# A change to a kernel

A Trainium2 kernel in raw Bass. Each change is traced through the code before it is run; then its result is given, and at the end why.

## The inputs

The reference program's inputs, by name, type and shape:

~~~text
L0_attn_x: float32 [4, 2048, 256]
L0_attn_in_proj_w: float32 [256, 768]
L0_attn_in_proj_b: float32 [768]
L0_attn_out_proj_w: float32 [256, 256]
L0_attn_out_proj_b: float32 [256]
L0_attn_freqs: float32 [2, 3]
L0_attn_mlp_w1: float32 [2, 7, 64]
L0_attn_mlp_b1: float32 [2, 64]
L0_attn_mlp_w2: float32 [2, 64, 64]
L0_attn_mlp_b2: float32 [2, 64]
L0_attn_mlp_w3: float32 [2, 64, 256]
L0_attn_mlp_b3: float32 [2, 256]
L0_attn_decay: float32 [2, 256]
L0_attn_conv_w: float32 [2, 3, 1, 256]
L0_attn_conv_b: float32 [2, 256]
L0_attn_gate_w: float32 [2, 256, 256]
L0_attn_gate_b: float32 [2, 256]
L0_ffn_fast_b: float32 [16, 16]
L0_ffn_w_fc: float32 [1024, 256]
L0_ffn_w_proj: float32 [256, 1024]
L0_ffn_u: float32 [1024, 16]
L0_ffn_v: float32 [16, 256]
L0_ffn_gate: float32 []
~~~

## The kernel

This version passes the check below. Parts that the changes do not touch are left out, as marked.

~~~python
from contextlib import ExitStack
import concourse.bass as bass
from concourse import mybir
F32 = mybir.dt.float32
F32R = mybir.dt.float32r
I32 = mybir.dt.int32
ALU = mybir.AluOpType
ACT = mybir.ActivationFunctionType
AX = mybir.AxisListType
P = 128
B, L, D = 4, 2048, 256
KT = D // P
HID, RANK = 1024, 16
HT = HID // P
ORDERS, FO, EMB = 2, 64, 3
CH = 512
TT = CH // P
CPB = L // CH
NCH = B * CPB
NA = L // P
BW = 64
SIDES = P // BW
SLOTS_V = D // SIDES
TB = CH // BW
NB = L // BW
PADDED = BW - 1 + L
NEAR = 5
# ... lines 28 to 31 left out
GC = 8
PAIR = GC // SIDES // SIDES
GROUPS = ORDERS * D // GC
GPI = D // GC // (NCH // ORDERS)
ITERS = NCH // ORDERS
# ... lines 37 to 39 left out
SLOTS = 4
TIME_ROW = 64
def setup_stage(nc, hbm, ident, bv_row, flag, V, GC1, Wv, Win, Wgate, eps, half, load_first, norm, weff):
    (in_w, in_b, out_b, freqs, w1, b1, w2, b2, w3, b3, decay, gate_w, fast_b, w_fc, w_proj, u, v, gate,
     filters, fc_hi, fc_lo, proj_t, scales) = hbm
    with ExitStack() as ctx:
        def sb(name, shape, dt=F32):
            return ctx.enter_context(nc.sbuf_tensor(name, shape, dt))
        def sem(name):
            return ctx.enter_context(nc.semaphore(name))
        Vf = V[:, :, :, :].rearrange("p n a c -> p (n a c)")
        Gf = GC1[:, :, :, :].rearrange("p n a c -> p (n a c)")
# ... lines 52 to 113 left out
        ctx.enter_context(nc.allow_non_contiguous_dma(reason="a few small vectors, one value a partition"))
        block = ctx.enter_context(nc.Block())
        @block.sync
        def _(sp):
# ... lines 118 to 137 left out
            for o in range(ORDERS):
                rows = slice(o * FO, (o + 1) * FO)
# ... lines 140 to 151 left out
            rows = filters.rearrange("(w p) j -> p w j", p=P)
# ... lines 153 to 177 left out
        def _(pool):
            pool.iota(jint, [[1, L]], base=0, channel_multiplier=0).then_inc(iota_ready, 1)
            pool.iota(prow[:, :], [[0, 1]], base=0, channel_multiplier=1).then_inc(iota_ready, 1)
            pool.memset(ident[:, :], 0.0).then_inc(ident_zero, 1)
            pool.wait_ge(ident_zero, 1)
            pool.affine_select(out=ident[:, :], in_=ident[:, :], compare_op=ALU.not_equal, fill=1.0, base=0,
                               pattern=[[-1, P]], channel_multiplier=1).then_inc(ident_ready, 1)
            pool.memset(eps[:, :], 1e-5).then_inc(eps_ready, 1)
            pool.memset(half[:, :], -0.5).then_inc(eps_ready, 1)
            pool.wait_ge(eps_ready, 2)
            rstd(pool, 0, True)
            normalise(pool, 0, 0)
        @block.vector
        def _(dve):
# ... lines 192 to 220 left out
            def ternary(nat, tern, sc, th, m, width):
# ... lines 222 to 228 left out
                for i in range(m):
                    last = dve.scalar_tensor_tensor(out=tern[:, i, :], in0=nat[:, i, :], scalar=th[:, i:i + 1],
# ... lines 231 to 234 left out
            for i in range(HT):
                last = dve.scalar_tensor_tensor(out=fc_tern[:, i, :], in0=fc_tern[:, i, :], scalar=fsc[:, i:i + 1],
                                                in1=ps[:, 4 + i // 2, (i % 2) * D:(i % 2 + 1) * D], op0=ALU.mult, op1=ALU.add)
            last.then_inc(tern_ready, 1)
            def filter_tile(w):
# ... lines 240 to 245 left out
                for i, (first, end) in enumerate(((MID_FROM, FAR_FROM), (FAR_FROM, L))):
                    part = hT[:, w, L - end:L - first] if w < KT else hT[:, w, first:end]
# ... lines 248 to 277 left out
        def _(act):
# ... lines 279 to 305 left out
        def _(pe):
# ... lines 307 to 357 left out
def wait_alone(eng, sem, value, passed):
    eng.wait_ge(sem, value)
    eng.sem_inc(passed, 1)
def split_mm(pe, out, w, x, start, stop, **more):
    pe.matmul(out, w[0], x[0], start=start, stop=False, **more)
    pe.matmul(out, w[1], x[0], start=False, stop=False, **more)
    return pe.matmul(out, w[0], x[1], start=False, stop=stop, **more)
def norm_steps(xt, norms, eps, half, x_loaded, stat_done, aggr_done, rstd_step, xn_ready, dve_passed, pool_passed):
    stats, mv, ve, rs, nt = norms[:, :, 0:6], norms[:, :, 6:8], norms[:, :, 8], norms[:, :, 9], norms[:, :, 10]
    def statistics(dve, c, c0, first=False):
# ... lines 368 to 375 left out
    def rstd(pool, c, first=False):
# ... lines 377 to 400 left out
def project_stage(nc, x, xnT_hbm, gc2_hbm, ident, bv_row, V, GC1, Wv, Win, Wgate, eps, xt, x_loaded, xn_ready, norm, taps, bias_in, gc2_saved, xn, xcs, load_ahead):
    with ExitStack() as ctx:
        def sb(name, shape, dt=F32):
            return ctx.enter_context(nc.sbuf_tensor(name, shape, dt))
        def sem(name):
            return ctx.enter_context(nc.semaphore(name))
# ... lines 407 to 413 left out
        pT = ctx.enter_context(nc.psum_tensor("pT", [P, KT, CH], F32))
        pn = ctx.enter_context(nc.psum_tensor("pn", [P, TB, SLOTS_V], F32))
        pc = ctx.enter_context(nc.psum_tensor("pc", [P, 4, CH], F32))
        sp_passed = sem("sp_passed")
# ... lines 418 to 432 left out
        ctx.enter_context(nc.allow_non_contiguous_dma(reason="a few small vectors, one value a partition"))
        block = ctx.enter_context(nc.Block())
# ... lines 435 to 446 left out
        def blocks(row):
            return row.rearrange("p (b j) -> p b j", j=BW)
        def mixed(c):
            return xc_blocks[:, :, c, :] if c < KT else blocks(xc[:, c, :])
# ... lines 451 to 456 left out
        def _(sp):
            sp.sem_inc(gc2_saved, 16)
            def load_x(c, c0):
                sp.dma_start(xt[c0 % 2][:, :, :], x_tile(x, c)).then_inc(x_loaded[c0 % 2], 16)
            def step(s, s0):
                front, ahead, back = has(s0)
                if s0 + 3 < NCH:
                    wait_alone(sp, xT_mm, s + 2, sp_passed)
                    load_x(s + 3, s0 + 3)
                if ahead:
                    for part, done in ((0, xn_hi_done), (1, xn_split)):
                        wait_alone(sp, done, s + 2, sp_passed)
                        sp.dma_start(xnT_hbm[part, bass.ds(s + 1, 1)].rearrange("c p k t -> (c p) k t"),
                                     xn[part][:, :, :].bitcast(F32)).then_inc(xn_saved[part], 16)
                if s0 == NCH:
                    sp.wait_ge(xT_mm, NCH)
                    sp.wait_ge(v_mm, NCH)
                    sp.wait_ge(ctrl_mm, 4 * NCH)
                    for part in range(2):
                        sp.wait_ge(xn_saved[part], 16 * NCH)
                    load_ahead[0](sp)
                if back:
                    wait_alone(sp, gc_done, 4 * s + 4, sp_passed)
                    sp.dma_start(gc2_hbm[bass.ds(s - 1, 1)].rearrange("c p k t -> (c p) k t"), xc[:, KT:2 * KT, :]).then_inc(gc2_saved, 16)
            steps(sp, step)
        @block.gpsimd
        def _(pool):
            def step(s, s0):
                if s0 + 2 < NCH:
                    rstd(pool, s + 2)
                    normalise(pool, s + 2, s0 + 2)
            steps(pool, step)
            pool.wait_ge(gate_mm, 4 * NCH + KT)
            pool.wait_ge(xn_saved[0], 16 * NCH)
            pool.wait_ge(xn_saved[1], 16 * NCH)
            load_ahead[1](pool)
        @block.vector
        def _(dve):
# ... lines 495 to 497 left out
            def step(s, s0):
                front, ahead, back = has(s0)
                par, k = s0 % 2, s0 % 4
                def halo(c):
                    near, far, inner_far, inner_near = (0, CH + 1, CH, 1) if c >= KT else (CH + 1, 0, 1, CH)
# ... lines 503 to 518 left out
                def low(c):
                    if back:
                        dve.wait_ge(xc_hi_done, 4 * s - 4 + c + 1)
                        dve.tensor_tensor(blocks(xcs[c // KT][1][:, c % KT, :]), mixed(c), blocks(xcs[c // KT][0][:, c % KT, :].bitcast(F32)),
                                          ALU.subtract).then_inc(xc_split, 1)
                def gated(c):
                    dve.wait_ge(gate_done, 4 * s - 4 + c + 1)
                    dve.tensor_tensor(mixed(c), blocks(pc[:, c, :]), mixed(c), ALU.mult).then_inc(gc_done, 1)
# ... lines 527 to 563 left out
        def _(act):
            act.activation(table[:, :], eps[:, 0:1], ACT.Sigmoid)
            act.wait_ge(bias_in, 16 * 11)
            def step(s, s0):
# ... lines 568 to 578 left out
                def high(c):
                    if back:
                        act.wait_ge(xc_ready, 4 * s + c + 1)
                        act.activation(blocks(xcs[c // KT][0][:, c % KT, :]), mixed(c), ACT.Copy).then_inc(xc_hi_done, 1)
# ... lines 583 to 617 left out
                if back:
# ... lines 619 to 622 left out
                    act.activation(GC1[:, bass.ds(batch(act, s - 1, s0 - 1), 1), TB * pk:TB * pk + TB, :].rearrange("p n a c -> p (n a) c"),
                                   pn[:, :, :], ACT.Copy).then_inc(gc1_stored, 1)
            steps(act, step)
        @block.tensor
        def _(pe):
            pe.sem_inc(gate_mm, 4)
            pe.sem_inc(gcT_mm, 1)
            Wv_sides = Wv[:, :, :].rearrange("p k (h s c) -> p k h s c", h=KT, s=SIDES)
            def step(s, s0):
                front, ahead, back = has(s0)
                if front:
                    pe.wait_ge(xn_split, s + 1)
                    for c in range(4):
                        if s0 >= 1:
                            pe.wait_ge(gc_done, 4 * s - 4 + c + 1)
                        for k in range(KT):
                            ws = slice(c * P, (c + 1) * P)
# ... lines 640 to 652 left out
                def gates(o):
                    pe.wait_ge(xc_split, 4 * s - 4 + KT * o + KT)
                    for co in range(KT):
                        c = KT * o + co
                        if front:
                            pe.wait_ge(ctrl_copied, 4 * s + c + 1)
                        else:
                            pe.wait_ge(gc_done, 4 * s - 4 + c + 1)
                        for k in range(KT):
                            ws = slice(co * P, (co + 1) * P)
                            last = split_mm(pe, pc[:, c, :], (Wgate[0][:, KT * o + k, ws], Wgate[1][:, KT * o + k, ws]),
                                            (xcs[o][0][:, k, :], xcs[o][1][:, k, :]), k == 0, k == KT - 1)
                        last.then_inc(gate_mm, 1)
# ... lines 666 to 676 left out
                if back:
                    gates(1)
# ... lines 679 to 681 left out
                    else:
                        pe.wait_ge(gc1_stored, s)
                    for i in range(TB):
                        last = pe.transpose(pn[:, TB - 1 - i, :], xc_blocks[:, i, :, :].rearrange("p k j -> p (k j)"), ident[:, :])
                    last.then_inc(gcT_mm, 1)
            steps(pe, step)
def lags(order, A0, count):
# ... lines 689 to 695 stand in the diff
        def sem(name):
            return ctx.enter_context(nc.semaphore(name))
        wproj = sb("wproj", [P, HT, D], F32R)
        Tmid = [sb(f"Tmid{i}", [P, SIDES * PAIR, MID * BW]) for i in range(2)]
        vwin = [sb(f"vwin{i}", [P, SIDES, PAIR, B, NB]) for i in range(2)]
        srow = sb("srow", [P, D])
        xb = sb("xb", [P, TT, D])
        bo_row = sb("bo_row", [P, D])
        r = [sb(f"r{i}", [P, CH]) for i in range(2)]
# ... lines 705 to 711 stand in the diff
        group_mm, window_done = sem("group_mm"), sem("window_done")
        far_loaded, far_used = sem("far_loaded"), sem("far_used")
        y_out = sem("y_out")
        mid_loaded = [sem(f"mid_loaded{i}") for i in range(2)]
        xb_loaded, xb_biased = sem("xb_loaded"), sem("xb_biased")
        scaled = sem("scaled")
        xf_ready = sem("xf_ready")
        fc_mm = sem("fc_mm")
        relu_done = sem("relu_done")
# ... lines 721 to 735 stand in the diff
            for i in range(2):
                sp.sem_inc(mid_loaded[i], 16 * SIDES)
            tail = sp.value_load(flag[0:1, 0:1], min_val=0, max_val=1)
            def loads(order, far):
                def body(m, it, first):
                    for g in range(GPI):
# ... lines 742 to 747 stand in the diff
                        middle = sp.value_load(flag[0:1, bass.ds(G + 1, 1)], min_val=0, max_val=1)
                        with sp.If(middle > 0):
                            load(Tmid[g % 2], NEAR, MID, mid_loaded[g % 2])
                        with sp.Else():
                            wait_alone(sp, mid_loaded[g % 2], it * (GPI * 8 * SIDES) + (g // 2 + 1) * (16 * SIDES), sp_passed)
                            sp.sem_inc(mid_loaded[g % 2], 16 * SIDES)
                        if far:
                            wait_alone(sp, group_mm, G + 2, sp_passed)
# ... lines 756 to 771 stand in the diff
            def load_xn(c, i):
                load_tokens(pool, c, i)
            def load_xb(it, first=False):
                if not first:
                    wait_alone(pool, xf_saved, it * 16, pool_passed)
                pool.dma_start(xb[:, :, :], x_tiles[bass.ds(it, 1)].rearrange("c p i d -> (c p) i d")).then_inc(xb_loaded, 16)
                wait_alone(pool, xb_loaded, it * 16 + 16, pool_passed)
                pool.tensor_tensor(xb[:, :, :], xb[:, :, :], bo_row[:, :].unsqueeze(1).broadcast_to([P, TT, D]), ALU.add).then_inc(xb_biased, 1)
            def save_xf(it):
                wait_alone(pool, xf_ready, it + 2, pool_passed)
                pool.dma_start(xf_hbm[bass.ds(it, 1)].rearrange("c p i d -> (c p) i d"), xb[:, :, :]).then_inc(xf_saved, 16)
            pool.dma_start(bo_row[:, :], bass.AP(out_b.tensor, 0, [[0, P], [1, D]])).then_inc(bo_in, 16)
            pool.dma_start(srow[:, :], bass.AP(scales.tensor, 0, [[0, P], [1, D]])).then_inc(srow_in, 16)
            pool.wait_ge(xn_loaded, 32)
# ... lines 786 to 788 left out
            with pool.Fori(0, NCH // 2 - 1) as pair:
                for i in range(2):
                    c = pair * 2 + (1 + i)
                    wait_alone(pool, fc_mm, c * HT + HT, pool_passed)
                    wait_alone(pool, xn_loaded, c * 32 + 32, pool_passed)
                    load_xn(c + 1, i)
                    save_xf(c - 1)
                    load_xb(c)
# ... lines 797 to 807 stand in the diff
                dve.tensor_tensor(pp[:, :, :], pp[:, :, :], srow[:, :].unsqueeze(1).broadcast_to([P, TT, D]), ALU.mult).then_inc(scaled, 1)
            def add(it):
                dve.wait_ge(scaled, it + 1)
                dve.wait_ge(xb_biased, it + 1)
                dve.tensor_tensor(xb[:, :, :], pp[:, :, :], xb[:, :, :], ALU.add).then_inc(xf_ready, 1)
            def square(it, m):
                j = m % 2
                dve.wait_ge(relu_done, it * HT + (m + 3))
                dve.tensor_tensor(r[j][:, :], r[j][:, :], r[j][:, :], ALU.mult).then_inc(sq_done, 1)
            def low(it, m):
# ... lines 818 to 824 stand in the diff
                    out = Vs[:, :, bass.ds(channels(m, g), PAIR), :]
                    y = py[g % 2][:, :, 0:PAIR, :, :].rearrange("p r l n a -> p r l (n a)")
                    dve.wait_ge(group_mm, G + 3)
                    if order == 0:
                        dve.tensor_tensor(out, y, Gs[:, :, bass.ds(channels(m, g), PAIR), :], ALU.mult).then_inc(y_out, 1)
                    else:
                        dve.tensor_copy(out, y).then_inc(y_out, 1)
                    square(it, 2 * g)
                    if closing:
                        scale(it - 1)
                    low(it, 2 * g)
# ... lines 836 to 846 stand in the diff
            act.sem_inc(relu_done, 2)
            def window(order, m, it, g):
                G = it * GPI + g
                act.wait_ge(group_mm, G + 1)
                if order:
                    act.wait_ge(y_out, G - GROUPS // ORDERS + 3)
                act.activation(vwin[g % 2][:, :, :, :, :].rearrange("p b l n a -> p b l (n a)"),
                               Vs[:, :, bass.ds(channels(m, g), PAIR), :], ACT.Copy).then_inc(window_done, 1)
            def activate(it, m):
# ... lines 856 to 862 stand in the diff
            def body(order, m, it, last):
                for g in range(GPI):
                    if g < GPI - 1:
                        window(order, m, it, g + 1)
                    elif not last:
                        window(order, m + 1, it + 1, 0)
# ... lines 869 to 880 stand in the diff
            pe.sem_inc(proj_mm, 2)
            pe.sem_inc(xf_ready, 1)
            tail = pe.value_load(flag[0:1, 0:1], min_val=0, max_val=1)
            def fc(it, m, even, passed=None):
                if m == 0:
                    pe.wait_ge(w_in[0], 16)
                    pe.wait_ge(w_in[1], 16)
                    pe.wait_ge(xn_loaded, it * 32 + 32)
                pe.wait_ge(relu_done, it * HT + (m + 1))
# ... lines 890 to 896 stand in the diff
            def proj(it, m, passed=None):
                pe.wait_ge(r_split, it * HT + (m + 3))
                if m == 0:
                    pe.wait_ge(w_in[2], 16)
                    pe.wait_ge(xf_ready, it + 1)
                for i in range(TT):
                    for n, part in enumerate((r_hi, r_lo)):
                        last = pe.matmul(pp[:, i, :], part[m % 2][:, i * P:(i + 1) * P], wproj[:, m, :],
                                         start=(m == 0 and n == 0 and i % 2 == 0), stop=(m == HT - 1 and n == 1),
                                         skip_group_check=True)
                        if i == n == 0 and passed is not None:
                            last.then_inc(passed, 1)
                last.then_inc(proj_mm, 1)
            def mixed(order, far):
                def body(m, it, first):
                    for g in range(GPI):
                        G = it * GPI + g
                        def conv(tile, l, A0, count):
                            for A in range(A0, A0 + count):
                                j = A - A0 if order else A0 + count - 1 - A
                                for side in range(SIDES):
                                    rows = slice(side * BW, (side + 1) * BW)
# ... lines 919 to 924 left out
                        pe.wait_ge(y_out, G + 1)
                        pe.wait_ge(window_done, G + 1)
                        wait_alone(pe, T_loaded[g % 2], it * (GPI * 8 * SIDES) + (g // 2 + 1) * (16 * SIDES), pe_passed)
# ... lines 928 to 930 left out
                        if late:
                            proj(*late[0])
                        fc(it, 2 * g, m % 2)
                        middle = pe.value_load(flag[0:1, bass.ds(G + 1, 1)], min_val=0, max_val=1)
                        with pe.If(middle > 0):
                            wait_alone(pe, mid_loaded[g % 2], it * (GPI * 8 * SIDES) + (g // 2 + 2) * (16 * SIDES), pe_passed)
                            for l in range(PAIR):
                                conv(Tmid[g % 2], l, NEAR, MID)
                        for j in range(FARS if far else 0):
                            wait_alone(pe, far_loaded, G * (16 * SIDES * FARS) + 16 * SIDES * (j + 1), pe_passed)
                            for l in range(PAIR):
                                last = conv(T[1 - g % 2], l, NEAR + MID + NEAR * j, NEAR)
                            last.then_inc(far_used, 1)
                        if late:
# ... lines 945 to 1059 stand in the diff
                for t in range(TB):
                    last = pe.transpose(pT[i][:, t, :, :].rearrange("p k j -> p (k j)"), V[:, c // CPB, (c % CPB) * TB + t, :], ident[:, :])
                last.then_inc(yT_mm, 1)
            def projected(c, j):
                i = j % 2
                pe.wait_ge(yg_split, c + 1)
                pe.wait_ge(out_ready, c + 1)
                for t in range(TT):
                    ts = slice(t * P, (t + 1) * P)
                    for k in range(KT):
# ... lines 1070 to 1083 stand in the diff
    fc_hi = nc.dram_tensor("fc_hi", [P, KT, HID], F32).ap()
    fc_lo = nc.dram_tensor("fc_lo", [P, KT, HID], F32).ap()
    proj_t = nc.dram_tensor("proj_t", [P, HT, D], F32).ap()
    xnT_hbm = nc.dram_tensor("xnT_hbm", [2, NCH, P, KT, CH], F32).ap()
    gc2_hbm = nc.dram_tensor("gc2_hbm", [NCH, P, KT, CH], F32).ap()
    scales = nc.dram_tensor("scales", [1, D], F32).ap()
    xf_hbm = nc.dram_tensor("xf_hbm", [NCH, P, TT, D], F32).ap()
    with ExitStack() as ctx:
        def sb(name, shape, dt=F32):
            return ctx.enter_context(nc.sbuf_tensor(name, shape, dt))
        ident = sb("ident", [P, P])
        bv_row = sb("bv_row", [P, SLOTS_V])
        flag = sb("flag", [1, 1 + GROUPS], I32)
        eps, half = sb("eps", [P, TT]), sb("half", [P, TT])
        V = sb("V", [P, B, NB, SLOTS_V])
        GC1 = sb("GC1", [P, B, NB, SLOTS_V])
        lead = sb("lead", [P, 2 * SIDES * PAIR * NEAR * BW])
        split_a = sb("split_a", [P, 2, KT * CH], F32R)
        split_b = sb("split_b", [P, 2, KT * CH], F32R)
        xm = sb("tokens", [P, 2, 2, KT, CH], F32R)
        T = [lead[:, i * SIDES * PAIR * NEAR * BW:(i + 1) * SIDES * PAIR * NEAR * BW].rearrange("p (c j) -> p c j", c=SIDES * PAIR) for i in range(2)]
        wfc = [half_.rearrange("p (k h) -> p k h", k=KT) for half_ in (split_a[:, :, :].rearrange("p s (k c) -> p (s k c)", k=KT), split_b[:, :, :].rearrange("p s (k c) -> p (s k c)", k=KT))]
        T_loaded = [ctx.enter_context(nc.semaphore(f"T_loaded{i}")) for i in range(2)]
        w_in = [ctx.enter_context(nc.semaphore(n)) for n in ("fc_hi_in", "fc_lo_in", "down_in")]
        xn_loaded = ctx.enter_context(nc.semaphore("xn_loaded"))
        gc2_saved = ctx.enter_context(nc.semaphore("gc2_saved"))
        with ExitStack() as weights:
# ... lines 1111 to 1115 left out
            Wgate = [weights.enter_context(nc.sbuf_tensor(f"wgate_{part}", [P, ORDERS * KT, D], F32R)) for part in ("hi", "lo")]
# ... lines 1117 to 1120 left out
            x_loaded = [weights.enter_context(nc.semaphore(f"x_loaded{i}")) for i in range(2)]
            stat_done, aggr_done, rstd_step, xn_ready = (weights.enter_context(nc.semaphore(n)) for n in ("stat_done", "aggr_done", "rstd_step", "xn_ready"))
            dve_passed, pool_passed = (weights.enter_context(nc.semaphore(n)) for n in ("dve_norm_passed", "pool_norm_passed"))
            norm = norm_steps(xt, norms, eps, half, x_loaded, stat_done, aggr_done, rstd_step, xn_ready, dve_passed, pool_passed)
            bias_in = weights.enter_context(nc.semaphore("bias_in"))
            hankel = bass.AP(filters.tensor, 0, [[1, BW], [PADDED, ORDERS * D], [1, L]])
            def load_T(sp, buf, order, channel, A0, count, s):
                at = lags(order, A0, count)
                for side in range(SIDES):
                    row = channel * SIDES + (order * D + side * SLOTS_V)
                    sp.dma_start(buf[side * BW:(side + 1) * BW], hankel[:, bass.ds(row, SIDES * PAIR), at:at + count * BW]).then_inc(s, 16)
            def load_tokens(eng, c, i):
                for part in range(2):
                    eng.dma_start(xm[:, i, part, :, :].bitcast(F32), xnT_hbm[part, bass.ds(c, 1)].rearrange("c p k t -> (c p) k t")).then_inc(xn_loaded, 16)
            def load_leading(sp):
                load_T(sp, T[0], 0, 0, 0, NEAR, T_loaded[0])
                for i, src in enumerate((fc_hi, fc_lo)):
                    sp.dma_start(wfc[i].bitcast(F32), src).then_inc(w_in[i], 16)
            def load_first_tokens(pool):
                load_tokens(pool, 0, 0)
            def load_first(sp):
# ... lines 1142 to 1144 left out
                for o in range(ORDERS):
# ... lines 1146 to 1148 left out
                    sp.dma_start(taps[:, cs, 4], conv_b[o, :].rearrange("(c p) -> p c", p=P)).then_inc(bias_in, 16)
                    sp.dma_start(taps[:, cs, 5], gate_b[o, :].rearrange("(c p) -> p c", p=P)).then_inc(bias_in, 16)
            setup_stage(nc, hbm, ident, bv_row, flag, V, GC1, Wv, Win, Wgate, eps, half, load_first, norm,
                        [xm[:, i, :, :, :].rearrange("p s k t -> p (s k t)").rearrange("p (k h) -> p k h", k=KT) for i in range(2)])
            project_stage(nc, x, xnT_hbm, gc2_hbm, ident, bv_row, V, GC1, Wv, Win, Wgate, eps, xt, x_loaded, xn_ready, norm, taps, bias_in, gc2_saved, xn, xcs,
                          (load_leading, load_first_tokens))
        Gf = GC1[:, :, :, :].rearrange("p n a c -> p (n a c)")
        slot = KT * CH
# ... lines 1157 to 1162 stand in the diff
        def load_gates(sp, c, j):
            saved = gc2_hbm[bass.ds(c, 1)].rearrange("c (s p) k t -> (c k) p s t", s=SIDES)
            for k in range(KT):
                sp.dma_start(gc2[j][k * BW:(k + 1) * BW], saved[k]).then_inc(gc2_loaded[j], 16)
        def load_sum(sp, c, j):
            sp.dma_start(xf[j], xf_hbm[bass.ds(c, 1)].rearrange("c p i d -> (c p) i d")).then_inc(xf_loaded[j], 16)
        def load_output(sp):
            sp.wait_ge(gc2_saved, 16 * NCH + 16)
            for k in range(KT):
                sp.dma_start(wo[k * BW:(k + 1) * BW], out_w.rearrange("(k s p) c -> k p s c", k=KT, s=SIDES)[k]).then_inc(wo_in, 16)
            for j in range(SLOTS):
# ... lines 1174 to 1181 stand in the diff
        "ffn_u", "ffn_v", "ffn_gate"]
def kernel(**inputs):
    import numpy as _np
    import concourse.bacc as _bacc
    from concourse import mybir as _mybir
    from concourse.bass_utils import run_bass_kernel_spmd as _run
    nc = _bacc.Bacc("TRN2", target_bir_lowering=False, num_devices=1)
    arrays, args = {}, []
    for name in _INS:
        a = _np.ascontiguousarray(inputs["L0_" + name])
        arrays[f"in_{name}"] = a
        args.append(nc.dram_tensor(f"in_{name}", a.shape, _mybir.dt.from_np(a.dtype), kind="ExternalInput").ap())
# ... lines 1194 to 1197 left out
~~~

## The check

Each version is built for the chip and then run in the instruction-level simulator with its race detector on. The run must end, and the outputs must be finite and agree with the reference within bounds. A version can fail by a data race, a semaphore race, a deadlock, NaN or inf, wrong values, a read of memory that it has not written, or a refusal by the build. The simulator fills memory that was never written with NaN and refuses most reads of bytes that still belong to an earlier tile.

## Change 1, to the kernel above

~~~diff
--- before.py
+++ after.py
@@ -689,7 +689,8 @@
     return BW * (NB - A0 - count) if order == 0 else BW * A0
 def channels(m, g):
     return m * (GPI * PAIR) + g * PAIR
-def mix_stage(nc, load_output, xf_saved, gc2_saved, x, filters, fc_hi, fc_lo, proj_t, xnT_hbm, xf_hbm, out_b, scales, flag, V, GC1, T, wfc, xm, T_loaded, w_in, xn_loaded, load_T, load_tokens):
+def mix_stage(nc, load_output, xf_saved, gc2_saved, x, filters, fc_hi, fc_lo, proj_t, xnT_hbm, xf_hbm, out_b, scales, flag, V, GC1, T, wfc, xm, split, T_loaded, w_in, xn_loaded, load_T, load_tokens,
+              out, load_gates, load_sum, ident, gc2, xf, wo, yg, gc2_loaded, xf_loaded, wo_in):
     with ExitStack() as ctx:
         def sb(name, shape, dt=F32):
             return ctx.enter_context(nc.sbuf_tensor(name, shape, dt))
@@ -705,7 +706,7 @@
         r_hi = [sb(f"r_hi{i}", [P, CH], F32R) for i in range(2)]
         r_lo = [sb(f"r_lo{i}", [P, CH], F32R) for i in range(2)]
         py = [ctx.enter_context(nc.psum_tensor(f"py{i}", [P, SIDES, 2 * PAIR, B, NB], F32)) for i in range(2)]
-        pf = [ctx.enter_context(nc.psum_tensor(f"pf{i}", [P, CH], F32)) for i in range(2)]
+        pf = ctx.enter_context(nc.psum_tensor("pf", [P, 2, CH], F32))
         pp = ctx.enter_context(nc.psum_tensor("pp", [P, TT, D], F32))
         bo_in, srow_in = sem("bo_in"), sem("srow_in")
         sp_passed, pool_passed, pe_passed = sem("sp_passed"), sem("pool_passed"), sem("pe_passed")
@@ -721,15 +722,28 @@
         sq_done, r_hi_done = sem("sq_done"), sem("r_hi_done")
         r_split = sem("r_split")
         proj_mm = sem("proj_mm")
+        pT = [p[:, :, :, :, :].rearrange("p r l n a -> p (r l n a)").rearrange("p (t k j) -> p t k j", t=TB, k=KT) for p in py]
+        po = [pf[:, :, :].rearrange("p j (t d) -> p (j t) d", d=D), pp[:, :, :]]
+        wos = [xm[:, 0, 0, :, :].rearrange("p k t -> p (k t)")[:, part * KT * D:(part + 1) * KT * D].rearrange("p (k d) -> p k d", k=KT) for part in range(2)]
+        ygs = [[split[:, part, :].rearrange("p (k t) -> p k t", k=KT) for part in range(2)], [xm[:, 1, part, :, :] for part in range(2)]]
+        out_tiles = out.rearrange("n (q i p) d -> (n q) p i d", i=TT, p=P)
+        wo_hi_ready, wo_split = sem("wo_hi_ready"), sem("wo_split")
+        yT_mm, yg_ready = sem("yT_mm"), sem("yg_ready")
+        yg_hi_done, yg_split = sem("yg_hi_done"), sem("yg_split")
+        out_mm, out_ready = sem("out_mm"), sem("out_ready")
+        out_saved = [sem(f"out_saved{i}") for i in range(SLOTS)]
         ctx.enter_context(nc.allow_non_contiguous_dma(reason="a few small vectors, one value a partition"))
         block = ctx.enter_context(nc.Block())
         Vs = V[:, :, :, :].rearrange("p n a (b c) -> p b c (n a)", b=SIDES)
         Gs = GC1[:, :, :, :].rearrange("p n a (b c) -> p b c (n a)", b=SIDES)
-        def lagging(eng, order, body):
+        def lagging(eng, order, body, closing=False):
             if order == 0:
                 body(0, 0, True)
-            with eng.Fori(1 - order, ITERS) as m:
+            end = ITERS - (closing and order == ORDERS - 1)
+            with eng.Fori(1 - order, end) as m:
                 body(m, m + ITERS * order, False)
+            if end < ITERS:
+                body(end, end + ITERS * order, False)
         @block.sync
         def _(sp):
             sp.sem_inc(group_mm, 2)
@@ -742,6 +756,10 @@
                         G = it * GPI + g
                         def load(buf, A0, count, s):
                             load_T(sp, buf, order, channels(m, g), A0, count, s)
+                        if g == 0 and isinstance(it, int) and it == NCH - 1:
+                            sp.wait_ge(y_out, GROUPS // ORDERS + 2)
+                            sp.wait_ge(xf_saved, 16 * SLOTS)
+                            load_output(sp)
                         if not first or g:
                             wait_alone(sp, group_mm, G + 1, sp_passed)
                             load(T[g % 2], 0, NEAR, T_loaded[g % 2])
@@ -756,16 +774,31 @@
                             for j in range(FARS):
                                 load(T[1 - g % 2], NEAR + MID + NEAR * j, NEAR, far_loaded)
                                 wait_alone(sp, far_used, G * FARS + (j + 1), sp_passed)
-                lagging(sp, order, body)
-            with sp.If(tail > 0):
+                lagging(sp, order, body, True)
+            def gates(c, j):
+                wait_alone(sp, yg_ready, c - SLOTS + 3, sp_passed)
+                load_gates(sp, c, j)
+            def sums(c, j):
+                wait_alone(sp, out_saved[j], (c - j) * (16 // SLOTS), sp_passed)
+                load_sum(sp, c, j)
+            def stages(far):
                 for order in range(ORDERS):
-                    loads(order, True)
+                    loads(order, far)
+                sp.wait_ge(xf_saved, 16 * NCH)
+                for c in (SLOTS, SLOTS + 1):
+                    gates(c, c % SLOTS)
+                with sp.Fori(1, NCH // SLOTS - 1) as m:
+                    for j in range(SLOTS):
+                        gates(m * SLOTS + (j + 2), (j + 2) % SLOTS)
+                        sums(m * SLOTS + j, j)
+                for c in range(NCH - SLOTS, NCH):
+                    if c + 2 < NCH:
+                        gates(c + 2, (c + 2) % SLOTS)
+                    sums(c, c % SLOTS)
+            with sp.If(tail < 1):
+                stages(False)
             with sp.Else():
-                for order in range(ORDERS):
-                    loads(order, False)
-            sp.wait_ge(y_out, GROUPS // ORDERS + 2)
-            sp.wait_ge(xf_saved, 16 * SLOTS)
-            load_output(sp)
+                stages(True)
         @block.gpsimd
         def _(pool):
             x_tiles = x.rearrange("n (q i p) d -> (n q) p i d", i=TT, p=P)
@@ -797,11 +830,21 @@
             save_xf(NCH - 2)
             load_xb(NCH - 1)
             save_xf(NCH - 1)
+            with pool.Fori(0, NCH // SLOTS) as m:
+                for j in range(SLOTS):
+                    c = m * SLOTS + j
+                    wait_alone(pool, out_ready, c + 3, pool_passed)
+                    pool.dma_start(out_tiles[bass.ds(c, 1)].rearrange("c p i d -> (c p) i d"), xf[j]).then_inc(out_saved[j], 16)
+            for j in range(SLOTS):
+                pool.wait_ge(out_saved[j], 16 * NCH // SLOTS)
         @block.vector
         def _(dve):
             dve.wait_ge(gc2_saved, 16 * NCH + 16)
             dve.sem_inc(y_out, 2)
             dve.sem_inc(r_split, 2)
+            dve.sem_inc(yg_ready, 2)
+            dve.sem_inc(out_ready, 2)
+            dve.sem_inc(out_mm, 2)
             dve.wait_ge(srow_in, 16)
             def scale(it):
                 dve.wait_ge(proj_mm, it * HT + HT + 2)
@@ -818,7 +861,26 @@
                 j = m % 2
                 dve.wait_ge(r_hi_done, it * HT + (m + 1))
                 dve.tensor_tensor(r_lo[j][:, :], r[j][:, :], r_hi[j][:, :].bitcast(F32), ALU.subtract).then_inc(r_split, 1)
+            def blocks(rows):
+                return rows.rearrange("p k (t j) -> p k t j", j=BW)
+            def gated(c, j):
+                dve.wait_ge(yT_mm, c + 1)
+                dve.wait_ge(gc2_loaded[j], (c - j) * (16 * KT // SLOTS) + 16 * KT)
+                dve.tensor_tensor(blocks(yg[j % 2]), pT[j % 2].rearrange("p t k j -> p k t j"), blocks(gc2[j]), ALU.mult).then_inc(yg_ready, 1)
+            def yg_low(c, j):
+                i = j % 2
+                dve.wait_ge(yg_hi_done, c + 1)
+                dve.tensor_tensor(ygs[i][1], yg[i], ygs[i][0].bitcast(F32), ALU.subtract).then_inc(yg_split, 1)
+            def summed(c, j):
+                dve.wait_ge(out_mm, c + 3)
+                dve.wait_ge(xf_loaded[j], (c - j) * (16 // SLOTS) + 16)
+                dve.tensor_tensor(xf[j], po[j % 2], xf[j], ALU.add).then_inc(out_ready, 1)
+            def output(c, j):
+                gated(c, j)
+                summed(c - 2, (j + 2) % SLOTS)
+                yg_low(c, j)
             def body(order, m, it, first):
+                last = isinstance(it, int) and it == NCH - 1
                 for g in range(GPI):
                     G = it * GPI + g
                     closing = g == 0 and not first
@@ -836,11 +898,26 @@
                     if closing:
                         add(it - 1)
                     square(it, 2 * g + 1)
+                    if last and g == 1:
+                        dve.wait_ge(wo_hi_ready, 1)
+                        dve.tensor_tensor(wos[1], wo, wos[0].bitcast(F32), ALU.subtract).then_inc(wo_split, 1)
+                    if last and g == GPI - 1:
+                        gated(0, 0)
                     low(it, 2 * g + 1)
             for order in range(ORDERS):
-                lagging(dve, order, lambda m, it, first: body(order, m, it, first))
+                lagging(dve, order, lambda m, it, first: body(order, m, it, first), True)
+            yg_low(0, 0)
+            gated(1, 1)
             scale(NCH - 1)
             add(NCH - 1)
+            yg_low(1, 1)
+            for c in (2, 3):
+                output(c, c)
+            with dve.Fori(1, NCH // SLOTS) as m:
+                for j in range(SLOTS):
+                    output(m * SLOTS + j, j)
+            for c in (NCH - 2, NCH - 1):
+                summed(c, c % SLOTS)
         @block.scalar
         def _(act):
             act.dma_start(wproj[:, :, :].bitcast(F32), proj_t).then_inc(w_in[2], 16)
@@ -856,7 +933,7 @@
                 uu, j = it * HT + m, m % 2
                 act.wait_ge(fc_mm, uu + HT + 1)
                 act.wait_ge(r_split, uu + 1)
-                act.activation(r[j][:, :], pf[j][:, :], ACT.Relu).then_inc(relu_done, 1)
+                act.activation(r[j][:, :], pf[:, j, :], ACT.Relu).then_inc(relu_done, 1)
                 act.wait_ge(sq_done, uu + 1)
                 act.wait_ge(proj_mm, uu + 1)
                 act.activation(r_hi[j][:, :], r[j][:, :], ACT.Copy).then_inc(r_hi_done, 1)
@@ -869,12 +946,24 @@
                     elif order < ORDERS - 1:
                         window(order + 1, 0, it + 1, 0)
                     activate(it, 2 * g)
+                    if last and order == ORDERS - 1 and g == 0:
+                        act.wait_ge(wo_in, 16 * KT)
+                        act.wait_ge(fc_mm, (NCH - 1) * HT + HT)
+                        act.activation(wos[0], wo, ACT.Copy).then_inc(wo_hi_ready, 1)
                     activate(it, 2 * g + 1)
             window(0, 0, 0, 0)
             for order in range(ORDERS):
                 with act.Fori(0, ITERS - 1) as m:
                     body(order, m, m + ITERS * order, False)
                 body(order, ITERS - 1, ITERS * order + ITERS - 1, True)
+            def high(c, i):
+                act.wait_ge(yg_ready, c + 3)
+                act.wait_ge(out_mm, c + 1)
+                act.activation(ygs[i][0], yg[i], ACT.Copy).then_inc(yg_hi_done, 1)
+            act.wait_ge(fc_mm, NCH * HT + HT)
+            with act.Fori(0, NCH // 2) as m:
+                for i in range(2):
+                    high(m * 2 + i, i)
         @block.tensor
         def _(pe):
             pe.sem_inc(fc_mm, HT)
@@ -890,7 +979,7 @@
                 ws = slice(m * P, (m + 1) * P)
                 for k in range(KT):
                     tokens = [xm[:, bass.ds(even, 1), part, k, :].rearrange("p s t -> p (s t)") for part in range(2)]
-                    last = split_mm(pe, pf[m % 2][:, :], (wfc[0][:, k, ws], wfc[1][:, k, ws]), tokens, k == 0, k == KT - 1)
+                    last = split_mm(pe, pf[:, m % 2, :], (wfc[0][:, k, ws], wfc[1][:, k, ws]), tokens, k == 0, k == KT - 1)
                     if k == 0 and passed is not None:
                         last.then_inc(passed, 1)
                 last.then_inc(fc_mm, 1)
@@ -945,115 +1034,6 @@
                             proj(*late[1], group_mm)
                         fc(it, 2 * g + 1, m % 2, None if late else group_mm)
                 lagging(pe, order, body)
-                if order == ORDERS - 1:
-                    proj(NCH - 1, HT - 2)
-                    proj(NCH - 1, HT - 1)
-            with pe.If(tail > 0):
-                for order in range(ORDERS):
-                    mixed(order, True)
-            with pe.Else():
-                for order in range(ORDERS):
-                    mixed(order, False)
-def output_stage(nc, out, load_gates, load_sum, xf_saved, ident, V, gc2, xf, wo, gc2_loaded, xf_loaded, wo_in):
-    with ExitStack() as ctx:
-        def sb(name, shape, dt=F32):
-            return ctx.enter_context(nc.sbuf_tensor(name, shape, dt))
-        def sem(name):
-            return ctx.enter_context(nc.semaphore(name))
-        yg = [sb(f"yg{i}", [P, KT, CH]) for i in range(2)]
-        ygs = [[sb(f"yg_{part}{i}", [P, KT, CH], F32R) for part in ("hi", "lo")] for i in range(2)]
-        wos = [sb("wo_hi", [P, KT, D], F32R), sb("wo_lo", [P, KT, D], F32R)]
-        pT = [ctx.enter_context(nc.psum_tensor(f"pyT{i}", [P, TB, KT, BW], F32)) for i in range(2)]
-        po = [ctx.enter_context(nc.psum_tensor(f"po{i}", [P, TT, D], F32)) for i in range(2)]
-        sp_passed, pool_passed = sem("sp_passed"), sem("pool_passed")
-        wo_hi_ready, wo_split = sem("wo_hi_ready"), sem("wo_split")
-        yT_mm = sem("yT_mm")
-        yg_ready = sem("yg_ready")
-        yg_hi_done, yg_split = sem("yg_hi_done"), sem("yg_split")
-        out_mm = sem("out_mm")
-        out_ready = sem("out_ready")
-        out_saved = [sem(f"out_saved{i}") for i in range(SLOTS)]
-        block = ctx.enter_context(nc.Block())
-        def chunks(eng, body, lead):
-            for c in range(lead):
-                body(c, c)
-            with eng.Fori(0, NCH // SLOTS - 1) as m:
-                for j in range(SLOTS):
-                    body(m * SLOTS + (lead + j), (lead + j) % SLOTS)
-            for c in range(NCH - SLOTS + lead, NCH):
-                body(c, c % SLOTS)
-        out_tiles = out.rearrange("n (q i p) d -> (n q) p i d", i=TT, p=P)
-        @block.sync
-        def _(sp):
-            sp.wait_ge(xf_saved, 16 * NCH)
-            def gates(c, j):
-                wait_alone(sp, yg_ready, c - SLOTS + 3, sp_passed)
-                load_gates(sp, c, j)
-            def sums(c, j):
-                wait_alone(sp, out_saved[j], (c - j) * (16 // SLOTS), sp_passed)
-                load_sum(sp, c, j)
-            for c in (SLOTS, SLOTS + 1):
-                gates(c, c % SLOTS)
-            with sp.Fori(1, NCH // SLOTS - 1) as m:
-                for j in range(SLOTS):
-                    gates(m * SLOTS + (j + 2), (j + 2) % SLOTS)
-                    sums(m * SLOTS + j, j)
-            for c in range(NCH - SLOTS, NCH):
-                if c + 2 < NCH:
-                    gates(c + 2, (c + 2) % SLOTS)
-                sums(c, c % SLOTS)
-        @block.gpsimd
-        def _(pool):
-            with pool.Fori(0, NCH // SLOTS) as m:
-                for j in range(SLOTS):
-                    c = m * SLOTS + j
-                    wait_alone(pool, out_ready, c + 3, pool_passed)
-                    pool.dma_start(out_tiles[bass.ds(c, 1)].rearrange("c p i d -> (c p) i d"), xf[j]).then_inc(out_saved[j], 16)
-            for j in range(SLOTS):
-                pool.wait_ge(out_saved[j], 16 * NCH // SLOTS)
-        @block.scalar
-        def _(act):
-            def high(c, i):
-                act.wait_ge(yg_ready, c + 3)
-                act.wait_ge(out_mm, c + 1)
-                act.activation(ygs[i][0][:, :, :], yg[i][:, :, :], ACT.Copy).then_inc(yg_hi_done, 1)
-            act.wait_ge(wo_in, 16 * KT)
-            act.activation(wos[0][:, :, :], wo, ACT.Copy).then_inc(wo_hi_ready, 1)
-            with act.Fori(0, NCH // 2) as m:
-                for i in range(2):
-                    high(m * 2 + i, i)
-        @block.vector
-        def _(dve):
-            dve.sem_inc(yg_ready, 2)
-            dve.sem_inc(out_ready, 2)
-            dve.sem_inc(out_mm, 2)
-            def blocks(rows):
-                return rows.rearrange("p k (t j) -> p k t j", j=BW)
-            def gated(c, j):
-                dve.wait_ge(yT_mm, c + 1)
-                dve.wait_ge(gc2_loaded[j], (c - j) * (16 * KT // SLOTS) + 16 * KT)
-                dve.tensor_tensor(blocks(yg[j % 2][:, :, :]), pT[j % 2][:, :, :, :].rearrange("p t k j -> p k t j"), blocks(gc2[j]), ALU.mult).then_inc(yg_ready, 1)
-            def low(c, j):
-                i = j % 2
-                dve.wait_ge(yg_hi_done, c + 1)
-                dve.tensor_tensor(ygs[i][1][:, :, :], yg[i][:, :, :], ygs[i][0][:, :, :].bitcast(F32), ALU.subtract).then_inc(yg_split, 1)
-            def summed(c, j):
-                dve.wait_ge(out_mm, c + 3)
-                dve.wait_ge(xf_loaded[j], (c - j) * (16 // SLOTS) + 16)
-                dve.tensor_tensor(xf[j], po[j % 2][:, :, :], xf[j], ALU.add).then_inc(out_ready, 1)
-            def body(c, j):
-                gated(c, j)
-                if not isinstance(c, int) or c >= 2:
-                    summed(c - 2, (j + 2) % SLOTS)
-                low(c, j)
-                if isinstance(c, int) and c == 0:
-                    dve.wait_ge(wo_hi_ready, 1)
-                    dve.tensor_tensor(wos[1][:, :, :], wo, wos[0][:, :, :].bitcast(F32), ALU.subtract).then_inc(wo_split, 1)
-            chunks(dve, body, 2)
-            for c in (NCH - 2, NCH - 1):
-                summed(c, c % SLOTS)
-        @block.tensor
-        def _(pe):
             def transposed(c, j):
                 i = j % 2
                 pe.wait_ge(yg_ready, c + 1)
@@ -1070,14 +1050,26 @@
                         last = split_mm(pe, po[i][:, t, :], (ygs[i][0][:, k, ts], ygs[i][1][:, k, ts]),
                                         (wos[0][:, k, :], wos[1][:, k, :]), k == 0, k == KT - 1)
                 last.then_inc(out_mm, 1)
-            transposed(0, 0)
-            transposed(1, 1)
-            pe.wait_ge(wo_split, 1)
-            projected(0, 0)
-            for c in range(2, NCH):
-                transposed(c, c % SLOTS)
-                projected(c - 1, (c - 1) % SLOTS)
-            projected(NCH - 1, (NCH - 1) % SLOTS)
+            def stages(far):
+                for order in range(ORDERS):
+                    mixed(order, far)
+                pe.wait_ge(y_out, GROUPS + 2)
+                transposed(0, 0)
+                transposed(1, 1)
+                proj(NCH - 1, HT - 2)
+                proj(NCH - 1, HT - 1)
+                pe.wait_ge(wo_split, 1)
+                pe.wait_ge(relu_done, NCH * HT + 2)
+                projected(0, 0)
+                pe.wait_ge(xf_ready, NCH + 1)
+                for c in range(2, NCH):
+                    transposed(c, c % SLOTS)
+                    projected(c - 1, (c - 1) % SLOTS)
+                projected(NCH - 1, (NCH - 1) % SLOTS)
+            with pe.If(tail < 1):
+                stages(False)
+            with pe.Else():
+                stages(True)
 def conv_ffn_kernel(nc, x, in_w, in_b, out_w, out_b, freqs, w1, b1, w2, b2, w3, b3, decay, conv_w, conv_b,
                     gate_w, gate_b, fast_b, w_fc, w_proj, u, v, gate, out):
     filters = nc.dram_tensor("filters", [ORDERS * D, PADDED], F32).ap()
@@ -1157,6 +1149,7 @@
         gc2 = [Gf[:, j * slot:(j + 1) * slot].rearrange("p (k t) -> p k t", k=KT) for j in range(SLOTS)]
         xf = [Gf[:, (SLOTS + j) * slot:(SLOTS + j + 1) * slot].rearrange("p (i d) -> p i d", i=TT) for j in range(SLOTS)]
         wo = Gf[:, 2 * SLOTS * slot:2 * SLOTS * slot + KT * D].rearrange("p (k c) -> p k c", k=KT)
+        yg = [Gf[:, (2 * SLOTS + 1 + j) * slot:(2 * SLOTS + 2 + j) * slot].rearrange("p (k t) -> p k t", k=KT) for j in range(2)]
         gc2_loaded, xf_loaded = ([ctx.enter_context(nc.semaphore(f"{n}{j}")) for j in range(SLOTS)] for n in ("gc2_loaded", "xf_loaded"))
         wo_in = ctx.enter_context(nc.semaphore("wo_in"))
         xf_saved = ctx.enter_context(nc.semaphore("xf_saved"))
@@ -1174,8 +1167,8 @@
                 load_gates(sp, j, j)
                 load_sum(sp, j, j)
         mix_stage(nc, load_output, xf_saved, gc2_saved, x, filters, fc_hi, fc_lo, proj_t, xnT_hbm, xf_hbm, out_b, scales, flag, V, GC1,
-                  T, wfc, xm, T_loaded, w_in, xn_loaded, load_T, load_tokens)
-        output_stage(nc, out, load_gates, load_sum, xf_saved, ident, V, gc2, xf, wo, gc2_loaded, xf_loaded, wo_in)
+                  T, wfc, xm, split_b, T_loaded, w_in, xn_loaded, load_T, load_tokens,
+                  out, load_gates, load_sum, ident, gc2, xf, wo, yg, gc2_loaded, xf_loaded, wo_in)
 _INS = ["attn_x", "attn_in_proj_w", "attn_in_proj_b", "attn_out_proj_w", "attn_out_proj_b", "attn_freqs",
         "attn_mlp_w1", "attn_mlp_b1", "attn_mlp_w2", "attn_mlp_b2", "attn_mlp_w3", "attn_mlp_b3", "attn_decay",
         "attn_conv_w", "attn_conv_b", "attn_gate_w", "attn_gate_b", "ffn_fast_b", "ffn_w_fc", "ffn_w_proj",
~~~

### Trace

1. Hunks in order.
   - `mix_stage` gains `split` and the output stage's arguments.
   - `pf` becomes one `[P, 2, CH]` tensor.
   - `pT` aliases `py`, and `po` aliases `pf` and `pp`. `wos` aliases `xm[:,0,0]`. `ygs` aliases `split_b` and `xm[:,1]`.
   - `lagging` can peel its last trip.
   - sp issues `load_output` at chunk 15, then the later gate and sum loads.
   - pool appends the output stores.
   - DVE gains `gated`, `yg_low`, `summed` and `output`, woven into its tail.
   - ACT makes `wos[0]` in chunk 15, then runs `high`.
   - `fc` and the relu index `pf[:, j, :]`.
   - `output_stage` and its barrier go. PE runs `transposed` and `projected` after the mix.
   - `yg` moves into `GC1`.

2. Constants. NCH=16, GROUPS=64, GPI=4, ITERS=8, PAIR=2, HT=8. Closing `lagging`: order 0 gives body(0,0), then m=1..7. Order 1 gives m=0..6, then body(7,15,False). `it == NCH - 1` is therefore a Python int exactly once. Order 0's peeled `it` is 0. No group is lost or doubled. PE keeps the unpeeled loop with the same counts.

3. Space. PSUM: each `py` is 2·4·4·32=1024 floats, two banks; `pf` has two and `pp` two, so all eight banks as before. `pT` is 8·2·64=1024 floats. `po[0]` merges (j t) contiguously into four 256-column pieces, none crossing a bank. In SBUF, `yg` sits at floats 9216..11264 of `Gf`, which has 16384. `wo` ends at 8192+512=8704. No overlap. The removed stage only frees space.

4. Can the early `load_output` overwrite live GC1? It waits for `y_out` 34 = 2 + 32 order-0 groups. `Gs` is read only when `order == 0`. `xf_saved` 64 covers chunks 0..3, and saves are serial because `load_xb(c)` waits for `xf_saved` 16c before the next save. No hazard. A cycle? Sp only needs chunk 3 saved here, before loading group 60, and pool does not depend on group 60 for that.

5. `wos[0]` into `xm[:,0]`. The last tokens there are chunk 14: pool's last load is c=14, i=1, putting chunk 15 in index 1. ACT waits `fc_mm` 15·8+8=128 = 8 + 120, so every fc of chunks 0..14 is complete. Chunk 15 uses m=7, index 1. ACT's wait for `wo_in` 32 comes after `activate(15,0)`, which PE reaches in group 60. Sp queued `load_output` before group 60's T load, so there is no cycle. DVE's `wos[1]` waits `wo_hi_ready`, after `square(15,3)`, well past that point in ACT's stream.

6. `gated(0,0)` on DVE sits between `square(15,7)` and `low(15,7)`. Could it deadlock against PE? It needs `yT_mm` 1. PE issues `transposed(0,0)` after the mix and `y_out` 66 = 2+64, whose last increment comes earlier in DVE's same group. The last mix group needs projections only to m=5, `r_split` 128 = 2+126, given by `low(15,5)` in g=2. `fc(15,7)` needs `relu_done` 128, met by activate(15,5). PE's `transposed` precedes `proj(15,6)` and `proj(15,7)`. The latter needs `r_split` 130, from `low(15,7)`, which DVE reaches after `gated`. The order resolves.

7. Is `pT[0]` still being read as `py[0]`? `y_out` 66 follows DVE's last reads of both `py` tensors, so the transposes are ordered behind them. V is complete at the same count.

8. `high(0)` writes `split_b`, formerly `wfc[1]`. ACT first waits `fc_mm` 136 = 8+128, all fc done; this also frees `xm[:,1]` for `ygs[1]`. `yg_low(0,0)` waits `yg_hi_done` 1. `high(0)` needs `yg_ready` 3, which `gated(0)` gives, and `out_mm` 1, with 2 seeded. `gated(1,1)` needs `yT_mm` 2, already issued before the projections. Both operands have legal memories: DVE has one PSUM input, and ACT and DVE write F32R in SBUF.

9. DVE then runs `scale(15)` at `proj_mm` 130 = 2+128, then `add(15)`, raising `xf_ready` to 17. PE's `projected(0)` writes `pf`. It waits `relu_done` 130 = 2+128, all relu reads of `pf`, plus `wo_split` and `yg_split` 1. It does not touch `pp`. `projected(1)` writes `pp`, and is behind `xf_ready` 17, after `add(15)` read it. No bank conflict.

10. Steady state. c=2: `transposed(2)` needs `yg_ready` 3. `gated(2)` writes `yg[0]`, whose ACT read ended before `yg_low(0)`. `yT_mm` 3 follows `projected(0)`, itself behind `yg_split` 1, so DVE's own low read has also completed. `summed(0)` waits `out_mm` 3. `high(2)` waits `out_mm` 3, so `ygs[0]` is free. `projected(2)` waits `out_ready` 3. c=8: `gated` waits `gc2_loaded[0]` 8·8+32=96, three pairs of loads. The tail sums 14 and 15 use slots 2 and 3. All indices agree.

11. Sp tail: `gates(4)` waits `yg_ready` 3, gated(0) done. `sums(4)` waits `out_saved[0]` 16. It first waits `xf_saved` 256, reached after `xf_ready` 17, and DVE reaches `add(15)` with slots 0 and 1 already loaded. Pool's `out_ready` c+3 matches two seeds plus `summed(c)`. `out_saved` ends at 64 per slot, matching 16·16/4.

12. Semaphores with two incrementers. `out_mm` is seeded by DVE before DVE's `yg_split`, on which PE's first increment depends. `yg_ready` and `out_ready` are DVE's alone. Names: DVE's `out = Vs[...]` is local to `body`, so the parameter `out` used for `out_tiles` survives. `yg_low` does not replace `low`. `tail < 1` with swapped branches picks the same cases as `tail > 0`.

13. Forecast. The riskiest new access is `projected(0)` into `pf`, with `ygs[0]` over `wfc[1]`; `pe.wait_ge(relu_done, NCH * HT + 2)` and `act.wait_ge(fc_mm, NCH * HT + HT)` close them. The interleaved DVE tail shows no cycle. Some residual doubt lies in left-out lines and the builder's handling of the new views. A pass is expected.

Verdict before the run: it passes the check (chance of passing: 83 in 100).

### Result

The version passed the check. It also gave the right result on a Trainium2 chip.

## Why change 1 passed

A near version deadlocked:

~~~text
DeadlockException: Deadlock detected!
simulate(): machine quiescent with 45 timeline(s) still parked — deadlock:
  core 0 I-3537: parked on SemWait { wait: SyncWait { sync_type: semaphore, id: 194, ant_name: Some("group_mm"), wait_mode: sem_ge_reg, wait_value: None, wait_reg: Some("SP_tmp_3534") }, receive_overhead_ns: 0 }
  core 0 I-5207: parked on SemWait { wait: SyncWait { sync_type: semaphore, id: 204, ant_name: Some("xf_ready"), wait_mode: sem_ge_imm, wait_value: Some(17), wait_reg: None }, receive_overhead_ns: 8 }
[cut]
~~~

From that version to this one:

~~~diff
--- before.py
+++ after.py
@@ -757,4 +757,8 @@
                         def load(buf, A0, count, s):
                             load_T(sp, buf, order, channels(m, g), A0, count, s)
+                        if g == 0 and isinstance(it, int) and it == NCH - 1:
+                            sp.wait_ge(y_out, GROUPS // ORDERS + 2)
+                            sp.wait_ge(xf_saved, 16 * SLOTS)
+                            load_output(sp)
                         if not first or g:
                             wait_alone(sp, group_mm, G + 1, sp_passed)
@@ -771,5 +775,5 @@
                                 load(T[1 - g % 2], NEAR + MID + NEAR * j, NEAR, far_loaded)
                                 wait_alone(sp, far_used, G * FARS + (j + 1), sp_passed)
-                lagging(sp, order, body)
+                lagging(sp, order, body, True)
             def gates(c, j):
                 wait_alone(sp, yg_ready, c - SLOTS + 3, sp_passed)
@@ -781,7 +785,4 @@
                 for order in range(ORDERS):
                     loads(order, far)
-                sp.wait_ge(y_out, GROUPS // ORDERS + 2)
-                sp.wait_ge(xf_saved, 16 * SLOTS)
-                load_output(sp)
                 sp.wait_ge(xf_saved, 16 * NCH)
                 for c in (SLOTS, SLOTS + 1):
~~~

The easiest place to break is ACT's wait in chunk 15. After `activate(it, 2 * g)` at g=0 it executes `act.wait_ge(wo_in, 16 * KT)`, and `activate(15, 1)` stands behind that wait. Only `load_output(sp)` raises `wo_in`. The version keeps it ahead of group 60's T load, under `if g == 0 and isinstance(it, int) and it == NCH - 1:`. Passing True to `lagging` makes that `it` an integer for SP. Its own waits, `y_out` 34, `xf_saved` 64 and `gc2_saved` 272, need nothing from chunk 15.

The near version called `load_output(sp)` after both `loads`. There, group 60 can finish, giving `group_mm` 2+61=63. In group 61, `group_mm` is raised by `proj(*late[1], group_mm)`, ahead of `fc(15, 3)`. The lines that set `late` are left out, but the closing `proj(NCH - 1, HT - 2)` and `proj(NCH - 1, HT - 1)` imply `proj(15, 1)`, which needs `r_split` 124 from DVE's `low(15, 1)`. Before that, DVE's `square(15, 1)` needs `relu_done` 124, but without `activate(15, 1)` only 2+121=123 arrive. SP's load for group 63 waits for `group_mm` 64. The cycle is SP, PE, DVE, ACT, then `wo_in` back to SP.

The message shows SP on `group_mm` in I-3537; group 63 is the likely trip. I-5207 on `xf_ready` 17 is likely pool's last save, a downstream victim. ACT's wait is in the cut part. The rule comes from the code: each engine's stream passes its waits in program order.

The trace in hindsight. The forecast was right. Step 5 decided it: it names ACT's `wo_in` wait and finds `load_output` queued before group 60's T load, exactly what the near version lacks. Steps 4 and 6 complete it: the early loads need `y_out` 34 and `xf_saved` 64, and the late DVE, PE and ACT counts of 128 and 130 recount. Step 6's placement of the late projections rests partly on left-out lines. The pass settles the doubt about view handling by the builder for this version, and the separately reported chip run gave the right result.

To carry over. When a stage barrier is removed and an engine's wait for a load moves into the middle of an earlier loop, check that the load is issued before any wait in the issuing engine's stream that needs work behind that new wait.
